# A change to a kernel

A Trainium2 kernel in raw Bass. Each change is traced through the code before it is run; then its result is given, and at the end why.

## The inputs

From the reference program:

~~~python
kernel_name = 'mk_adaln_d1_jaxref_r8_fc2da2'
_drawn_inputs = setup_inputs
def setup_inputs(seed: int=0):
    np.random.seed(seed)
    _w = jnp.asarray
    def _L0_attn_setup():
        import math
        import jax, jax.numpy as jnp
        import numpy as np
        N_HEADS = 16
        LOCAL_HEADS = 8
        GLOBAL_HEADS = N_HEADS - LOCAL_HEADS
        WINDOW = 32
        NEG_INF = -1e+30
        key = jax.random.key(seed)
        ks = jax.random.split(key, 6)
        B, S, E = (1, 512, 128)
        inp = {'hidden_states': jax.random.normal(ks[0], (B, S, E), dtype=jnp.float32), 'Wq': jax.random.normal(ks[1], (E, E), dtype=jnp.float32) * (1.0 / math.sqrt(E)), 'Wk': jax.random.normal(ks[2], (E, E), dtype=jnp.float32) * (1.0 / math.sqrt(E)), 'Wv': jax.random.normal(ks[3], (E, E), dtype=jnp.float32) * (1.0 / math.sqrt(E)), 'Wo': jax.random.normal(ks[4], (E, E), dtype=jnp.float32) * (1.0 / math.sqrt(E)), 'bo': jnp.zeros((E,), dtype=jnp.float32)}
        return inp
    _L0_attn_in = _L0_attn_setup()
    def _L0_ffn_setup():
        import jax, jax.numpy as jnp
        import numpy as np
        E = 16
        H = 128
        F = 256
        TOP_K = 1
        B, S = (2, 128)
        key = jax.random.key(seed)
        ks = jax.random.split(key, 7)
        s = 0.02
        return {'hidden_states': jax.random.normal(ks[0], (B, S, H), jnp.float32), 'w_router': jax.random.normal(ks[1], (E, H), jnp.float32) * s, 'gate_up_proj': jax.random.normal(ks[2], (E, H, 2 * F), jnp.float32) * s, 'down_proj': jax.random.normal(ks[3], (E, F, H), jnp.float32) * s, 'w_gate': jax.random.normal(ks[4], (F, H), jnp.float32) * s, 'w_up': jax.random.normal(ks[5], (F, H), jnp.float32) * s, 'w_down': jax.random.normal(ks[6], (H, F), jnp.float32) * s}
    _L0_ffn_in = _L0_ffn_setup()
    _L0_c = _w((lambda *s: np.random.randn(*s).astype(np.float32) * 0.05)(4, 128))
    _L0_wmod = _w((lambda *s: np.random.randn(*s).astype(np.float32) * 0.05)(128, 6 * 128) * 128 ** (-0.5))
    _d = {'L0_attn_hidden_states': _L0_attn_in['hidden_states'], 'L0_attn_Wq': _L0_attn_in['Wq'], 'L0_attn_Wk': _L0_attn_in['Wk'], 'L0_attn_Wv': _L0_attn_in['Wv'], 'L0_attn_Wo': _L0_attn_in['Wo'], 'L0_attn_bo': _L0_attn_in['bo'], 'L0_ffn_w_router': _L0_ffn_in['w_router'], 'L0_ffn_gate_up_proj': _L0_ffn_in['gate_up_proj'], 'L0_ffn_down_proj': _L0_ffn_in['down_proj'], 'L0_ffn_w_gate': _L0_ffn_in['w_gate'], 'L0_ffn_w_up': _L0_ffn_in['w_up'], 'L0_ffn_w_down': _L0_ffn_in['w_down'], 'L0_c': _L0_c, 'L0_wmod': _L0_wmod}
    _x0 = _d['L0_attn_hidden_states']
    _d['L0_attn_hidden_states'] = jax.random.normal(jax.random.fold_in(jax.random.key(seed), 1), (4, 1024, 128), dtype=_x0.dtype)
    del _x0
    return _d
def setup_inputs(seed=0):
    import zlib
    import numpy as np
    out = dict(_drawn_inputs(seed))
    spreads = {'L0_attn_bo': (0.0, 0.324)}
    factors = {'L0_ffn_w_router': 8.0,
     'L0_ffn_gate_up_proj': 8.0,
     'L0_ffn_down_proj': 8.0,
     'L0_ffn_w_gate': 8.0,
     'L0_ffn_w_up': 8.0,
     'L0_ffn_w_down': 8.0}
    for name, (base, spread) in spreads.items():
        noise = np.random.default_rng([zlib.crc32(name.encode()), seed]).standard_normal(out[name].shape)
        drawn = base * np.exp(spread * noise) if base else spread * noise
        out[name] = jnp.asarray(drawn.astype(out[name].dtype))
    for name, factor in factors.items():
        out[name] = (out[name] * factor).astype(out[name].dtype)
    return out
~~~

## The kernel

This version passes the check below. Parts that the changes do not touch are left out, as marked.

~~~python
from contextlib import ExitStack
import concourse.bass as bass
from concourse import mybir
F32 = mybir.dt.float32
BF16 = mybir.dt.bfloat16
I32 = mybir.dt.int32
ALU = mybir.AluOpType
ACT = mybir.ActivationFunctionType
AX = mybir.AxisListType
P = 128
B, S, E = 4, 1024, 128
TPB = S // P
NT = B * TPB
# ... lines 14 to 17 left out
NE, F = 16, 256
# ... lines 19 to 27 left out
WE = 2 * F + 2 * E
REGION = B * S + P
RW = E + 1
ONES = 1 + 0x3F80 / 2 ** 23
HALF = 512
def adaln_kernel(nc, x, wqT, wkT, wvT, woT, bo, wrT, gate_up, down, wgT, wuT, wdT, cT, wmod, out):
    ctx = ExitStack()
    with ctx:
# ... lines 36 to 43 left out
        x_sb = sb("x_sb", [P, NT, E])
# ... lines 45 to 51 left out
        mod_rows = sb("mod_rows", [P, B, 4, E])
        attn_sb = sb("attn_sb", [P, NT, E])
        dense_w = dict(wo=sb("wo", [P, E]), wr=sb("wr", [P, NE]), wg=sb("wg", [P, F]), wu=sb("wu", [P, F]),
                       wd=sb("wd", [P, 2, E]), wo_gated=sb("wo_gated", [P, B, E]),
                       wd_gated=sb("wd_gated", [P, B, 2, E]), blank=sb("blank", [P, 2 * NE, RW]))
        bo_sb = sb("bo_sb", [P, E])
        work = sb("work", [P, 31000])
        sorted_d = nc.dram_tensor("sorted_d", [NE * REGION + NE * P, RW], F32, kind="Internal").ap()
        expert_d = nc.dram_tensor("expert_d", [(NT + 2 * NE) * P, E], F32, kind="Internal").ap()
        s_setup_stored = setup(nc, sem, psum, work, x, x_sb, wqT, wkT, wvT, bo, bo_sb, cT, wmod, ident, identb, mask_qk, mask_kq,
              mask_lq, mask_lk, mod_cols, mod_rows, q_parts_d, k_parts_d, v_d)
        attention(nc, sem, psum, work, attn_sb, ident, identb, mask_qk, mask_kq, mask_lq, mask_lk, q_parts_d,
                  k_parts_d, v_d, s_setup_stored, x_sb, bo_sb, mod_rows, dense_w, woT, wrT, wgT, wuT, wdT, sorted_d)
        feed_forward(nc, sem, psum, work, x_sb, attn_sb, ident, mod_cols, mod_rows, dense_w, gate_up, down,
# ... lines 66 to 70 left out
def setup(nc, sem, psum, work, x, x_sb, wqT, wkT, wvT, bo, bo_sb, cT, wmod, ident, identb, mask_qk, mask_kq,
          mask_lq, mask_lk, mod_cols, mod_rows, q_parts_d, k_parts_d, v_d):
# ... lines 73 to 79 left out
    wq_sb, wk_sb, wv_sb = part(E), part(E), part(E)
    wmod_sb = part(6 * E)
# ... lines 82 to 88 left out
    xn = part(TPB * E).rearrange("p (t e) -> p t e", t=TPB)
# ... lines 90 to 118 left out
    with nc.Block() as block:
        @block.sync
        def _(sp):
# ... lines 122 to 124 left out
            sp.dma_start(x_sb[:, 0:TPB, :], xv[0]).then_inc(s_x0, 16)
            sp.dma_start(c_sb, cT).then_inc(s_wm, 16)
            sp.dma_start(wmod_sb, wmod).then_inc(s_wm, 16)
            for b in range(1, B):
                sp.dma_start(x_sb[:, b * TPB:(b + 1) * TPB, :], xv[b]).then_inc(s_x, 16)
            with sp.Fori(0, B) as b:
                cols = bass.ds(b * S, S)
# ... lines 132 to 136 left out
                sp.dma_start(v_d[bass.ds(b, 1)].rearrange("o p n -> (o p) n"),
# ... lines 138 to 192 left out
        def _(act):
# ... lines 194 to 232 left out
            for b in range(B):
                act.wait_ge(s_rows, b + 1)
                act.activation(mod_rows[:, b], psum[:, b % 2, :].rearrange("p (j e) -> p j e", j=4),
                               ACT.Copy).then_inc(s_rowsb, 1)
        @block.vector
        def _(dve):
            dve.sem_inc(s_rest, 4)
            set_ones(dve, 1)
            def statistics(b):
                for t in range(TPB):
                    dve.bn_stats(stats[:, t, :], x_sb[:, bass.ds(b * TPB + t, 1), :].rearrange("p o e -> p (o e)"))\
# ... lines 244 to 249 left out
                dve.tensor_scalar(ve, mv[:, :, 1], EPS, None, ALU.add).then_inc(s_ve, 1)
            def norm(b):
# ... lines 252 to 254 left out
                for t in range(TPB):
                    n = dve.tensor_scalar(xn[:, t, :], x_sb[:, bass.ds(b * TPB + t, 1), :].rearrange("p o e -> p (o e)"),
                                          mv[:, t, 0:1], rstd[:, t:t + 1], ALU.subtract, ALU.mult)
                n.then_inc(s_xn, 1)
            def copy_mod(b):
                dve.tensor_copy(mod_b, mod_cols[:, 0:2, bass.ds(b, 1)].rearrange("p j o -> p (j o)")).then_inc(s_modb, 1)
# ... lines 261 to 263 left out
            dve.tensor_scalar(c_exp, c_exp, 1.0, None, ALU.add).then_inc(s_c, 1)
# ... lines 265 to 267 left out
            dve.tensor_tensor(c_silu, c_exp, c_sb, ALU.mult).then_inc(s_c, 1)
            dve.wait_ge(s_c, 3)
            dve.tensor_copy(c_bc, c_silu.unsqueeze(2).broadcast_to([P, B, P])).then_inc(s_c, 1)
# ... lines 271 to 273 left out
            for j in (1, 3):
                dve.tensor_scalar(mod_cols[:, j, :], mod_cols[:, j, :], 1.0, None, ALU.add).then_inc(s_mod, 1)
# ... lines 276 to 280 left out
            def step(b):
                def rest_of(n, w, cols):
# ... lines 283 to 285 left out
                    dve.scalar_tensor_tensor(out=rest[:, w, cols], in0=psum[:, 2 + n, :],
                                             scalar=SCALE if w == 0 else 1.0, in1=q_parts[:, w, 0, cols],
                                             op0=ALU.mult, op1=ALU.subtract).then_inc(s_rest, 1)
# ... lines 289 to 306 left out
            dve.tensor_scalar(mod_rows[:, :, 2, :], mod_rows[:, :, 2, :], 1.0, None, ALU.add).then_inc(s_mod, 1)
        @block.tensor
        def _(pe):
            pe.wait_ge(s_wm, 32)
            pe.wait_ge(s_c, 3)
            for n, j in enumerate((0, 1, 3, 4)):
                mm = pe.matmul(psum[:, 4, n * B:(n + 1) * B], wmod_sb[:, j * E:(j + 1) * E], c_silu, start=True, stop=True)
# ... lines 314 to 343 left out
            for b in range(B):
                if b > 1:
                    pe.wait_ge(s_rowsb, b - 1)
                pe.matmul(psum[:, b % 2, :], c_bc[:, b, :], wmod_sb[:, 2 * E:6 * E], start=True, stop=True).then_inc(s_rows, 1)
# ... lines 348 to 370 left out
def slot_steps(with_next):
    steps = []
    for kb in range(TPB):
        for part in range(4 if kb < 4 else 2):
            steps.append(("score_g", kb, part))
            if part == (2 if kb < 4 else 1) and kb:
                steps += [("weigh_g", kb - 1, half) for half in range(0 if kb <= 4 else 1, 2)]
# ... lines 378 to 410 left out
def attention(nc, sem, psum, work, attn_sb, ident, identb, mask_qk, mask_kq, mask_lq, mask_lk, q_parts_d,
              k_parts_d, v_d, s_setup_stored, x_sb, bo_sb, mod_rows, dense_w, woT, wrT, wgT, wuT, wdT, sorted_d):
# ... lines 413 to 432 left out
    sign = part(B * E).rearrange("p (b m) -> p b m", b=B)
    size = part(B * E).rearrange("p (b m) -> p b m", b=B)
    s_init = sem("attention_memory_set")
    s_gates = sem("gate_steps")
# ... lines 437 to 450 left out
    s_dense_w, s_dense_steps, s_blank = sem("dense_weights_in"), sem("dense_weights_gated"), sem("blank_rows_out")
# ... lines 452 to 469 left out
    with nc.Block() as block:
        @block.sync
        def _(sp):
            def load(b, u, quad):
                h0, to = 4 * (u + NU * quad), slice(4 * quad, 4 * quad + 4)
                cols = bass.ds(b * S, S)
                def parts(of, i0, i1):
                    return of[h0:h0 + 4, i0:i1, :, cols].rearrange("h i d s -> (i d) h s")
                for r in range(NPART):
                    row = r * NPART * D
                    sp.dma_start(q_rep[u][row:row + NPART * D, to, :], parts(q_parts_d, 0, NPART)).then_inc(s_load[u][quad], 16)
                    cut = row + (NPART - r) * D
                    sp.dma_start(k_rep[u][row:cut, to, :], parts(k_parts_d, r, NPART)).then_inc(s_load[u][quad], 16)
                    if r:
                        sp.dma_start(k_rep[u][cut:row + NPART * D, to, :], parts(k_parts_d, 0, r)).then_inc(s_load[u][quad], 16)
                vals = v_d[bass.ds(b, 1)].rearrange("o p (t h w) -> (o p) t h w", t=TPB, h=H)
                sp.dma_start(v_u[u][:, :, to, :], vals[:, :, h0:h0 + 4, :]).then_inc(s_load[u][quad], 16)
            def rows(u, quad, unit):
                sp.wait_ge(s_mrows[quad], unit + 1)
                for i in range(NPART):
                    sp.dma_start(q_rep[u][KS + i:KS + i + 1, 4 * quad:4 * quad + 4, :],
                                 m_rows[quad][i * 4 * TPB:(i + 1) * 4 * TPB, :]).then_inc(s_m[quad], 16)
            sp.sem_inc(s_m[L], 16)
            load(0, 0, G)
            load(0, 0, L)
            for s, value in s_setup_stored:
                sp.wait_ge(s, value)
            for name, w in (("wo", woT), ("wr", wrT), ("wg", wgT), ("wu", wuT)):
                sp.dma_start(dense_w[name][:, :], w).then_inc(s_dense_w, 16)
            sp.dma_start(dense_w["wd"][:, :, :], wdT.rearrange("(c p) e -> p c e", p=P)).then_inc(s_dense_w, 16)
            load(0, 1, G)
            rows(0, G, 0)
            load(0, 1, L)
            sp.wait_ge(s_zero, 3)
            sp.dma_start(sorted_d[NE * REGION:, :].rearrange("(r p) e -> p r e", p=P),
                         dense_w["blank"][:, NE:2 * NE, :]).then_inc(s_blank, 16)
            def slot(b, u, s, more):
                rows(u, L, s)
                if not isinstance(b, int):
                    sp.wait_ge(s_weigh, s * STEPS + TPB + 2)
                    load(b + 1, u, G)
                if more:
                    rows(1 - u, G, s + 1)
                if not isinstance(b, int):
                    sp.wait_ge(s_weigh, s * STEPS + STEPS + 2)
                    load(b + 1, u, L)
            over_slots(sp, slot)
            sp.wait_ge(s_blank, 16)
            for quad in (G, L):
                sp.wait_ge(s_m[quad], B * NU * ROWS + 16 * quad)
        @block.gpsimd
        def _(pool):
            def split(quad, unit):
                pool.wait_ge(s_max[quad], unit + 1)
                m = maxima[quad][:, :, 0:TPB]
                n = unit * 8 + quad * 4
                pool.tensor_tensor(m_parts[quad][:, 0], zero, m, ALU.subtract).then_inc(s_split, 1)
                pool.wait_ge(s_split, n + 1)
                pool.tensor_tensor(left[quad], m, m_parts[quad][:, 0], ALU.add).then_inc(s_split, 1)
                pool.wait_ge(s_split, n + 2)
                pool.tensor_tensor(m_parts[quad][:, 1], zero, left[quad], ALU.subtract).then_inc(s_split, 1)
                pool.wait_ge(s_split, n + 3)
                pool.tensor_tensor(left[quad], left[quad], m_parts[quad][:, 1], ALU.add).then_inc(s_split, 1)
                pool.wait_ge(s_split, n + 4)
                pool.tensor_tensor(m_parts[quad][:, 2], zero, left[quad], ALU.subtract).then_inc(s_mparts[quad], 1)
            pool.memset(zero, 0.0).then_inc(s_zero, 1)
            pool.memset(dense_w["blank"][:, :, 0:E], 0.0).then_inc(s_zero, 1)
            pool.iota(dense_w["blank"][:, :, E:E + 1].bitcast(I32), pattern=[[P, 2 * NE], [0, 1]], base=NT * P,
                      channel_multiplier=1).then_inc(s_zero, 1)
            pool.wait_ge(s_zero, 3)
            for j in (0, 3):
                g = mod_rows[:, :, j, :]
                for i, (out, a, b, op) in enumerate(((sign, g, 0.0, ALU.is_ge), (sign, sign, 2.0, ALU.mult),
                                                     (sign, sign, 1.0, ALU.subtract), (size, g, sign, ALU.mult),
                                                     (size, size, 0.25, ALU.max), (g, size, sign, ALU.mult))):
                    if isinstance(b, float):
                        pool.tensor_scalar(out, a, b, None, op).then_inc(s_gates, 1)
                    else:
                        pool.tensor_tensor(out, a, b, op).then_inc(s_gates, 1)
                    pool.wait_ge(s_gates, (0 if j == 0 else 6) + i + 1)
# ... lines 550 to 555 stand in the diff
                n = 0
                for step in slot_steps(more):
                    if step[0] == "score_g":
                        _, kb, i = step
                        heads = slice(i, i + 1) if kb < 4 else slice(2 * i, 2 * i + 2)
                        diagonal = probs[kb % 2][:, heads, 0:P]
                        pool.wait_ge(s_exp, s * SCORES + n + 3)
                        pool.sem_inc(s_seen, 1)
                        pool.affine_select(out=diagonal, in_=diagonal, compare_op=ALU.is_ge, fill=0.0, base=0,
                                           pattern=[[0, heads.stop - heads.start], [1, P]],
                                           channel_multiplier=-1).then_inc(s_masked, 1)
                        n += 1
                    elif step[0] == "score_l":
                        kt = step[1]
                        to = local_weights(kt)
                        done = s * STEPS + 2 * kt
                        pool.wait_ge(s_exp, s * SCORES + n + 3)
                        pool.sem_inc(s_seen, 1)
                        pool.affine_select(out=to[:, :, 0:P], in_=to[:, :, 0:P], compare_op=ALU.is_ge, fill=0.0, base=0,
                                           pattern=[[0, 4], [1, P]], channel_multiplier=-1).then_inc(s_banded, 1)
                        pool.wait_ge(s_banded, done + 1)
                        pool.sem_inc(s_seen, 1)
                        late = to[:, :, WINDOW:min(BAND, S - kt * P)]
                        pool.affine_select(out=late, in_=late, compare_op=ALU.is_ge, fill=0.0, base=0,
                                           pattern=[[0, 4], [-1, min(BAND, S - kt * P) - WINDOW]],
                                           channel_multiplier=1).then_inc(s_banded, 1)
                        n += 1
                    elif step == MAXIMA_G[-1]:
# ... lines 584 to 600 stand in the diff
            act.sem_inc(s_out_free, 1)
            def slot(b, u, s, more):
                n = r = turned = 0
                for step in slot_steps(more):
                    if step[0] in ("max_g", "max_l", "turn_m", "turn_o"):
                        r += 1
                        turned = r if step[0] == "turn_o" else turned
                    elif step[0] in ("score_g", "score_l"):
                        kt = step[1] + (TPB if step[0] == "score_l" else 0)
                        to = probs[kt % 2] if kt < TPB else local_weights(kt - TPB)
                        bank = 2 * (n % 2)
                        act.wait_ge(s_score, s * SCORES + n + 1)
                        first = step[0] == "score_l" or step[2] == 0
                        if first:
                            act.wait_ge(s_weigh, s * STEPS + (kt + 1 if kt < TPB else 2 if kt < TPB + EARLY else TPB))
                        if step[0] == "score_l":
                            w = min(BAND, S - step[1] * P)
                            dst = to[:, :, 0:w].rearrange("p (a c) q -> p a c q", a=2)
                            src = psum[:, bank:bank + 2, 0:2 * BAND].rearrange("p a (c q) -> p a c q", c=2)[:, :, :, 0:w]
                        elif step[1] < 4:
                            cols = S - step[1] * P
                            dst = to[:, step[2], 0:cols]
                            src = psum[:, bank:bank + 2, :].rearrange("p a q -> p (a q)")[:, 0:cols]
                        else:
                            cols = S - step[1] * P
                            dst = to[:, 2 * step[2]:2 * step[2] + 2, 0:cols]
                            src = psum[:, bank:bank + 2, 0:cols]
                        act.activation(dst, src, ACT.Exp).then_inc(s_exp, 1)
                        n += 1
                    elif step[0] == "out":
                        act.wait_ge(s_weigh, s * STEPS + (step[1] + 1) * TPB + 2)
                        act.wait_ge(s_ring, RING_A + s * RING + turned)
                        act.activation(o_sb, psum[:, 6:8, :].rearrange("p a q -> p (a q)"), ACT.Copy).then_inc(s_out_free, 1)
            over_slots(act, slot)
        @block.vector
        def _(dve):
            dve.memset(psum[:, 6:8, :], 0.0).then_inc(s_init, 1)
            dve.sem_inc(s_ring_free, 2)
            def run(step, s, n, place):
                kind = step[0]
                bank = psum[:, place]
                dve.wait_ge(s_ring, n + 1)
                if kind == "max_g":
                    _, h, i = step
                    pieces, (first, by, count) = MAX_BANKS[i]
                    cols = pieces[0][2]
                    dve.tensor_reduce(maxima[G][:, h, first:first + by * (count - 1) + 1:by],
                                      bank[:, 0:count * cols].rearrange("p (c k) -> p c k", c=count), AX.X,
                                      ALU.max).then_inc(s_ring_free, 1)
                elif kind == "max_l":
                    _, h = step
                    dve.tensor_reduce(maxima[L][:, h, 0:TPB], bank.rearrange("p (t k) -> p t k", t=TPB), AX.X,
                                      ALU.max).then_inc(s_ring_free, 1)
                elif kind == "turn_m":
                    quad = step[1]
                    if s is not None:
                        dve.wait_ge(s_m[quad], (s + 1) * ROWS if quad == G else s * ROWS + 16)
                    dve.tensor_copy(m_rows[quad][0:96, :], bank.bitcast(BF16)[0:96, 0:P]).then_inc(s_mrows[quad], 1)
                    dve.wait_ge(s_mrows[quad], 1 if s is None else s + 2 - quad)
                    dve.sem_inc(s_ring_free, 1)
            def after(step, n):
                if step == ("max_g", 3, len(MAX_BANKS) - 1):
                    dve.wait_ge(s_ring_free, n + 3)
                    m = maxima[G]
                    dve.tensor_tensor(m[:, :, 4:8], m[:, :, 4:8], m[:, :, 8:12], ALU.max).then_inc(s_max[G], 1)
                elif step == ("max_l", 3):
                    dve.wait_ge(s_ring_free, n + 3)
                    dve.sem_inc(s_max[L], 1)
            assert RING_A % 2
            for n, step in enumerate(FIRST):
                run(step, None, n, first_bank(n))
                after(step, n)
            def slot(b, u, s, more):
                n = 0
                for step in slot_steps(more):
                    if step[0] in ("max_g", "max_l", "turn_m"):
                        run(step, s, RING_A + s * RING + n, ring_bank(n))
                        after(step, RING_A + s * RING + n)
                        n += 1
                    elif step[0] == "turn_o":
# ... lines 681 to 687 left out
                        dve.tensor_tensor(
                            attn_sb[:, bass.ds(b * TPB + 4 * c, 4), h0 * D:(h0 + 4) * D].rearrange("p t (h d) -> p t h d", h=4),
                            bank[:, :, :, 0:D], inv[c].unsqueeze(3).broadcast_to([P, 4, 4, D]),
                            ALU.mult).then_inc(s_ring_free, 1)
# ... lines 692 to 694 left out
        def _(pe):
# ... lines 696 to 742 left out
            def slot(b, u, s, more):
                n = r = 0
                for step in slot_steps(more):
# ... lines 746 to 775 left out
                    elif kind == "weigh_g":
                        _, kb, half = step
                        done = (4 * (kb + 1) if kb < 4 else 16 + 2 * (kb - 3))
                        pe.wait_ge(s_masked, s * SCORES_G + done)
                        if kb == 0 and half == 0:
                            pe.wait_ge(s_out_free, s * 2 + 1)
                        q0 = max(kb * P, half * HALF)
                        w = (half + 1) * HALF - q0
                        for h in range(4):
                            mm = pe.matmul(psum[32 * h:32 * h + VW, 6 + half, q0 - half * HALF:HALF], v_u[u][:, kb, h, :],
                                           probs[kb % 2][:, h, q0 - kb * P:q0 - kb * P + w], start=kb == 0,
                                           stop=kb == (3 if half == 0 else 7), skip_group_check=True)
                        if half == 1:
                            mm.then_inc(s_weigh, 1)
                    elif kind == "weigh_l":
# ... lines 791 to 795 left out
                        for half in range(2):
                            q0, q1 = max(kt * P, half * HALF), min(end, (half + 1) * HALF)
                            if q1 <= q0:
                                continue
                            first = kt == 0 or (half == 1 and kt == 3)
                            for h in range(4):
                                mm = pe.matmul(psum[32 * h:32 * h + VW, 6 + half, q0 - half * HALF:q1 - half * HALF],
# ... lines 803 to 819 left out
def feed_forward(nc, sem, psum, work, x_sb, attn_sb, ident, mod_cols, mod_rows, dense_w, gate_up, down,
# ... lines 821 to 829 left out
    dense(nc, sem, psum, x_sb, attn_sb, ident, mod_cols, mod_rows, dense_w, gate_up, down, sorted_d, w_all,
# ... lines 831 to 833 left out
    combine(nc, sem, x_sb, attn_sb, mod_rows, expert_d, out)
def dense(nc, sem, psum, x_sb, attn_sb, ident, mod_cols, mod_rows, dense_w, gate_up, down, sorted_d, w_all,
          expert, tile_row, part):
    wr, wg, wu = dense_w["wr"][:, :], dense_w["wg"][:, :], dense_w["wu"][:, :]
    wo_gated, wd_gated = dense_w["wo_gated"], dense_w["wd_gated"]
# ... lines 839 to 844 left out
    h2m, cb_row = part(HALF), part(E)
# ... lines 846 to 851 left out
    before, ones = part(P // 2).bitcast(BF16), part(P // 2).bitcast(BF16)
# ... lines 853 to 879 left out
    def half(b, c, more=0):
        return b * 2 + c + more, b + (c + more) // 2, (c + more) % 2
    def tiles_of(t, b, c):
        return t[:, bass.ds(b * TPB + 4 * c, 4), :]
# ... lines 884 to 891 left out
    def blank_tails(eng, parity):
        eng.wait_ge(s_freed, 1)
        for e in range(parity, NE, 2):
            row = eng.value_load(free_i[0:1, e:e + 1], min_val=0, max_val=NE * REGION - P)
            eng.dma_start(sorted_d[bass.ds(row, P), :], dense_w["blank"][:, e, :]).then_inc(s_tail, 16)
    with nc.Block() as block:
        @block.sync
        def _(sp):
            w_e = w_all.rearrange("p (e w) -> p e w", e=NE)
            sp.dma_start(w_e[:, :, 0:2 * F], gate_up.rearrange("e h f -> h e f")).then_inc(s_ew, 16)
            for f in range(2):
                sp.dma_start(w_e[:, :, 2 * F + f * E:2 * F + (f + 1) * E],
# ... lines 904 to 908 left out
        def _(pool):
# ... lines 910 to 919 left out
            def norm(b, c, more):
                n, _, _ = half(b, c, more)
                pool.wait_ge(s_ve, n + 1)
                pool.tensor_tensor(rstd, ve, half_neg, ALU.pow).then_inc(s_rstd, 1)
            def scale(b, c, more):
                n, _, _ = half(b, c, more)
                pool.wait_ge(s_xn, n + 1)
                pool.tensor_tensor(h2m.rearrange("p (t e) -> p t e", t=4), xn.rearrange("p (t e) -> p t e", t=4),
                                   cb_row.unsqueeze(1).broadcast_to([P, 4, E]), ALU.mult).then_inc(s_h2m, 1)
# ... lines 929 to 940 left out
            def step(b, c):
                n, _, _ = half(b, c)
# ... lines 943 to 949 left out
                for t in range(4):
                    pool.indirect_dma_start(sorted_d[:, :], bass.IndirectOffsetOnAxis(ap=pos[c][:, t:t + 1], axis=0),
# ... lines 952 to 956 left out
        def _(act):
            def copy_attn(b, c, more):
                n, b2, c2 = half(b, c, more)
# ... lines 960 to 962 left out
            def copy_attnT(b, c, more):
                n, _, _ = half(b, c, more)
# ... lines 965 to 968 left out
            def modulate(b, c, more):
                n, b2, _ = half(b, c, more)
# ... lines 971 to 981 left out
            def step(b, c):
                n, _, _ = half(b, c)
# ... lines 984 to 998 left out
        def _(dve):
# ... lines 1000 to 1004 left out
            def copy_mod(b):
                dve.tensor_copy(mod_b, mod_cols[:, 2:4, bass.ds(b, 1)].rearrange("p j o -> p (j o)")).then_inc(s_modb, 1)
            def copy_row(b):
                dve.tensor_copy(cb_row, mod_rows[:, bass.ds(b, 1), 2, :].rearrange("p o e -> p (o e)")).then_inc(s_row, 1)
            def residual(b, c, more):
                n, b2, c2 = half(b, c, more)
                x4 = tiles_of(x_sb, b2, c2)
                dve.wait_ge(s_y, n + 1)
                dve.tensor_tensor(x4, psum[:, 1, :].rearrange("p (t e) -> p t e", t=4), x4, ALU.add).then_inc(s_x2, 1)
                dve.wait_ge(s_x2, n + 1)
                dve.tensor_copy(ve, half_neg).then_inc(s_aggr, 1)
                for t in range(4):
                    dve.bn_stats(stats[:, t, :], x_sb[:, bass.ds(b2 * TPB + 4 * c2 + t, 1), :].rearrange("p o e -> p (o e)"))\
# ... lines 1018 to 1023 left out
                dve.tensor_scalar(ve, mv[:, :, 1], EPS, None, ALU.add).then_inc(s_ve, 1)
            def norm(b, c, more):
                n, b2, c2 = half(b, c, more)
# ... lines 1027 to 1030 left out
                for t in range(4):
                    st = dve.tensor_scalar(xn[:, t * E:(t + 1) * E],
                                           x_sb[:, bass.ds(b2 * TPB + 4 * c2 + t, 1), :].rearrange("p o e -> p (o e)"),
                                           mv[:, t, 0:1], rstd[:, t:t + 1], ALU.subtract, ALU.mult)
                st.then_inc(s_xn, 1)
            def make_h2(b, c, more):
                n, b2, c2 = half(b, c, more)
                dve.wait_ge(s_h2m, n + 1)
                dve.tensor_tensor(tiles_of(attn_sb, b2, c2), h2m.rearrange("p (t e) -> p t e", t=4),
                                  mod_rows[:, bass.ds(b2, 1), 1, :].broadcast_to([P, 4, E]), ALU.add).then_inc(s_h2, 1)
# ... lines 1041 to 1047 left out
            def step(b, c):
                n, _, _ = half(b, c)
# ... lines 1050 to 1055 left out
                low = lower.unsqueeze(1).broadcast_to(shape)
# ... lines 1057 to 1059 left out
                then(dve.tensor_tensor(pick, logits, top.unsqueeze(2).broadcast_to(shape), ALU.is_equal))
                then(dve.tensor_tensor(pick, pick, low, ALU.mult))
                then(dve.tensor_reduce(best, pick, AX.X, ALU.max))
                then(dve.tensor_tensor(pick, low, best.unsqueeze(2).broadcast_to(shape), ALU.is_equal))
# ... lines 1064 to 1068 left out
                dve.tensor_tensor(act_s, psum[:, 6:8, :], silu, ALU.mult).then_inc(s_act, 1)
# ... lines 1070 to 1079 left out
                dve.tensor_tensor(rows[c][:, :, 0:E], tiles_of(attn_sb, b, c),
                                  gate_of.unsqueeze(2).broadcast_to([P, 4, E]), ALU.mult).then_inc(s_rows, 1)
                dve.tensor_copy(rows[c][:, :, E:E + 1].bitcast(I32),
                                token[:, bass.ds(b * TPB + 4 * c, 4)].unsqueeze(2).bitcast(I32))
                dve.wait_ge(s_rank, n + 1)
                then(dve.tensor_tensor(placed, psum[:, 2, 4 * NE:8 * NE].rearrange("p (t e) -> p t e", t=4),
                                       free_row.unsqueeze(1).broadcast_to(shape), ALU.add))
                then(dve.tensor_tensor(placed, placed, pick, ALU.mult))
                then(dve.tensor_reduce(pos_f, placed, AX.X, ALU.add))
                dve.tensor_copy(pos[c], pos_f).then_inc(s_pos, 1)
                then(dve.tensor_reduce(added, psum[:, 2, 8 * NE:12 * NE].rearrange("p (t e) -> p e t", t=4), AX.X, ALU.add))
                then(dve.tensor_tensor(free_row, free_row, added, ALU.add))
                x4 = tiles_of(x_sb, b, c)
                dve.wait_ge(s_dn, n + 1)
                dve.tensor_tensor(x4, psum[:, 0, :].rearrange("p (t e) -> p t e", t=4), x4, ALU.add).then_inc(s_x3, 1)
# ... lines 1095 to 1106 left out
            table(dve.tensor_tensor(cmp_n, count.unsqueeze(2).broadcast_to([P, NE, NT]),
                                   steps_of.unsqueeze(1).broadcast_to([P, NE, NT]), ALU.is_gt))
            table(dve.tensor_reduce(tiles, cmp_n, AX.X, ALU.add))
            cmp_e = cmp[:, 0:NE * NE].rearrange("p (e f) -> p e f", e=NE)
            table(dve.tensor_tensor(cmp_e, tri16, tiles.unsqueeze(1).broadcast_to([P, NE, NE]), ALU.mult))
            table(dve.tensor_reduce(ends, cmp_e, AX.X, ALU.add))
            cmp_s = cmp.rearrange("p (s e) -> p s e", s=ET)
            all_ends = ends.unsqueeze(1).broadcast_to([P, ET, NE])
            table(dve.tensor_tensor(cmp_s, slots.unsqueeze(2).broadcast_to([P, ET, NE]), all_ends, ALU.is_ge))
            table(dve.tensor_reduce(expert_f, cmp_s, AX.X, ALU.add))
            table(dve.tensor_tensor(cmp_s, cmp_s, all_ends, ALU.mult))
            table(dve.tensor_reduce(start_f, cmp_s, AX.X, ALU.max))
            table(dve.tensor_tensor(start_f, slots, start_f, ALU.subtract))
            table(dve.tensor_scalar(start_f, start_f, float(P), None, ALU.mult))
            table(dve.tensor_scalar(row_f, expert_f, float(REGION), None, ALU.mult))
            table(dve.tensor_tensor(row_f, row_f, start_f, ALU.add))
# ... lines 1123 to 1126 left out
        def _(pe):
            def turn_attn(b, c, more):
                n, _, _ = half(b, c, more)
# ... lines 1130 to 1137 left out
            def project(b, c, more):
                n, b2, _ = half(b, c, more)
# ... lines 1140 to 1142 left out
                for t in range(4):
                    mm = pe.matmul(psum[:, 1, tile[t]], attnT[:, tile[t]],
                                   wo_gated[:, bass.ds(b2, 1), :].rearrange("p o e -> p (o e)"), start=True, stop=True)
                mm.then_inc(s_y, 1)
            def turn_norm(b, c, more):
                n, _, _ = half(b, c, more)
# ... lines 1149 to 1161 left out
            def step(b, c):
                n, _, _ = half(b, c)
# ... lines 1164 to 1187 left out
                for t in range(3):
                    mm = pe.matmul(psum[:, 2, (5 + t) * NE:8 * NE], ones, pick_b[:, t:t + 1, :].broadcast_to([P, 3 - t, NE]),
# ... lines 1190 to 1194 left out
                for t in range(4):
                    for f in range(2):
                        mm = pe.matmul(psum[:, 0, tile[t]], act_s[:, f, tile[t]],
                                       wd_gated[:, bass.ds(b, 1), f, :].rearrange("p o e -> p (o e)"),
# ... lines 1199 to 1201 left out
def experts(nc, sem, psum, ident, sorted_d, expert_d, w_all, expert, tile_row, part):
# ... lines 1203 to 1228 left out
    with nc.Block() as block:
        @block.sync
        def _(sp):
            def load(i, c):
                row = sp.value_load(tile_row[0:1, bass.ds(i * 8 + c, 1)], min_val=0, max_val=NE * REGION + NE * P - P)
                sp.dma_start(h_in[c % 8], sorted_d[bass.ds(row, P), :]).then_inc(s_in[c % 8], 16)
# ... lines 1235 to 1241 left out
        def _(pool):
            def step(i, c):
                wait(pool, s_yout, i, 8, c + 1)
                pool.sem_inc(s_told, 1)
                pool.indirect_dma_start(expert_d[:, :],
                                        bass.IndirectOffsetOnAxis(ap=h_in[c % 8][:, E:E + 1].bitcast(I32), axis=0),
# ... lines 1248 to 1276 left out
        def _(dve):
            def copy_weights(i, c):
                if exists(i, c):
                    e = dve.value_load(expert[0:1, bass.ds(i * 8 + c, 1)], min_val=0, max_val=NE - 1)
                    wait(dve, s_y, i, 8, c - 3)
                    dve.tensor_copy(w_tile[c % 4], w_all[:, bass.ds(e * WE, WE)]).then_inc(s_w, 1)
            def mult(i, c):
                if exists(i, c):
                    wait(dve, s_silu, i, 8, c + 1)
                    wait(dve, s_y, i, 8, c - 1)
                    dve.tensor_tensor(act_e[c % 2], psum[:, 2 + c % 2, 2 * P:4 * P], silu_e[c % 2], ALU.mult).then_inc(s_act, 1)
            def step(i, c):
                copy_weights(i, c + 3)
                mult(i, c + 1)
            for c in range(3):
                copy_weights(0, c)
            mult(0, 0)
            over_tiles(dve, step)
        @block.tensor
        def _(pe):
            def turn(i, c):
                if exists(i, c):
                    wait(pe, s_in[c % 8], i, 16, (c // 8) * 16 + 16)
                    wait(pe, s_hT, i, 8, c - 1)
                    pe.transpose(psum[:, c % 2, 0:P], h_in[c % 8][:, 0:E], ident[:, :]).then_inc(s_turn, 1)
# ... lines 1302 to 1310 left out
            def down(i, c):
                wait(pe, s_act, i, 8, c + 1)
                wait(pe, s_yout, i, 8, c - 1)
                for f in range(2):
                    mm = pe.matmul(psum[:, 4 + c % 2, 0:P], act_e[c % 2][:, f * P:(f + 1) * P],
                                   w_tile[c % 4][:, 2 * F + f * E:2 * F + (f + 1) * E], start=f == 0, stop=f == 1)
# ... lines 1317 to 1325 left out
def combine(nc, sem, x_sb, attn_sb, mod_rows, expert_d, out):
# ... lines 1327 to 1331 left out
    def gate(eng, b):
        y = attn_sb[:, b * TPB:(b + 1) * TPB, :]
        eng.wait_ge(s_got[b], 16)
        eng.tensor_tensor(y, y, mod_rows[:, b:b + 1, 3, :].broadcast_to([P, TPB, E]), ALU.mult).then_inc(s_gated[b], 1)
    with nc.Block() as block:
        @block.sync
        def _(sp):
            for b in range(B):
                sp.dma_start(attn_sb[:, b * TPB:(b + 1) * TPB, :], expert_v[:, b]).then_inc(s_got[b], 16)
            for b in range(B):
                sp.wait_ge(s_sum, b + 1)
                sp.dma_start(out_v[:, b], x_sb[:, b * TPB:(b + 1) * TPB, :]).then_inc(s_out, 16)
# ... lines 1344 to 1349 left out
        def _(dve):
            for b in range(B):
                y = attn_sb[:, b * TPB:(b + 1) * TPB, :]
                x8 = x_sb[:, b * TPB:(b + 1) * TPB, :]
# ... lines 1354 to 1356 left out
                dve.tensor_tensor(x8, x8, y, ALU.add).then_inc(s_sum, 1)
def kernel(L0_attn_hidden_states, L0_attn_Wq, L0_attn_Wk, L0_attn_Wv, L0_attn_Wo, L0_attn_bo, L0_ffn_w_router,
# ... lines 1359 to 1376 left out
    out = nc.dram_tensor("out_dram", (B, S, E), F32, kind="ExternalOutput").ap()
# ... lines 1378 to 1380 left out
~~~

## The check

Each version is built for the chip and then run in the instruction-level simulator with its race detector on. The run must end, and the outputs must be finite and agree with the reference within bounds. A version can fail by a data race, a semaphore race, a deadlock, NaN or inf, wrong values, a read of memory that it has not written, or a refusal by the build. The simulator fills memory that was never written with NaN and refuses most reads of bytes that still belong to an earlier tile.

## Change 1, to the kernel above

~~~diff
--- before.py
+++ after.py
@@ -550,6 +550,12 @@
             for b in range(B):
                 pool.tensor_tensor(size[:, b, :], mod_rows[:, b, 0, :], bo_sb[:, :], ALU.mult).then_inc(s_gates, 1)
             pool.wait_ge(s_gates, 12 + B)
+            pool.wait_ge(s_dense_w, 80)
+            for b in range(B):
+                pool.tensor_tensor(dense_w["wo_gated"][:, b], dense_w["wo"][:, :], mod_rows[:, b, 0, :],
+                                   ALU.mult).then_inc(s_dense_steps, 1)
+                pool.tensor_tensor(dense_w["wd_gated"][:, b], dense_w["wd"][:, :, :],
+                                   mod_rows[:, b, 3:4, :].broadcast_to([P, 2, E]), ALU.mult).then_inc(s_dense_steps, 1)
             split(G, 0)
             split(L, 0)
             def slot(b, u, s, more):
@@ -584,17 +590,10 @@
                         split(G, s + 1)
                     elif step == MAXIMA_L[-1]:
                         split(L, s + 1)
+                half = x_sb[:, bass.ds(b * TPB + 4 * u, 4), :]
+                pool.tensor_tensor(half, half, size[:, bass.ds(b, 1), :].broadcast_to([P, 4, E]),
+                                   ALU.add).then_inc(s_gates, 1)
             over_slots(pool, slot)
-            for b in range(B):
-                xb = x_sb[:, b * TPB:(b + 1) * TPB, :]
-                pool.tensor_tensor(xb, xb, size[:, b, :].unsqueeze(1).broadcast_to([P, TPB, E]),
-                                   ALU.add).then_inc(s_gates, 1)
-            pool.wait_ge(s_dense_w, 80)
-            for b in range(B):
-                pool.tensor_tensor(dense_w["wo_gated"][:, b], dense_w["wo"][:, :], mod_rows[:, b, 0, :],
-                                   ALU.mult).then_inc(s_dense_steps, 1)
-                pool.tensor_tensor(dense_w["wd_gated"][:, b], dense_w["wd"][:, :, :],
-                                   mod_rows[:, b, 3:4, :].broadcast_to([P, 2, E]), ALU.mult).then_inc(s_dense_steps, 1)
         @block.scalar
         def _(act):
             act.sem_inc(s_exp, 2)
~~~

### Trace

1. The diff, hunk by hunk.
   - Hunk 1, in the Pool preamble: `pool.wait_ge(s_dense_w, 80)` and the eight `wo_gated`/`wd_gated` products now come before `split(G, 0)`. They touch `dense_w`, `mod_rows` and `s_dense_steps`.
   - Hunk 2a, at the end of Pool's `slot`: an in-place add on `x_sb[:, bass.ds(b * TPB + 4 * u, 4), :]` with `size[:, bass.ds(b, 1), :]`, incrementing `s_gates`.
   - Hunk 2b, after `over_slots`: the four whole-batch adds, the wait on 80 and the products leave.

2. Could the earlier wait for 80 close a cycle? Pool now produces no `s_mparts` until five DMAs have landed. SP's order is `load(0, 0, G)`, `load(0, 0, L)`, the waits in `s_setup_stored`, then `wo`, `wr`, `wg`, `wu` and `wd`, each `then_inc(s_dense_w, 16)`: 5 × 16 = 80. Only after these come `load(0, 1, G)` and `rows(0, G, 0)`, which waits on `s_mrows[G]` and so on Pool. The setup stores belong to the previous block and need nothing from this one's Pool. SP's later `s_zero` wait for 3 is met by the memsets and iota that Pool issues first. No edge leads from the five DMAs back to Pool's split.

3. Is 80 a full count? The Trainium skill's DMA page warns that a partial value on a shared semaphore proves nothing about one transfer. Here 80 is the sum of all five, so all have landed.

4. Are the operands of the moved products final? `mod_rows[:, b, 0, :]` is rewritten at gate step 6 and j = 3 at step 12. Each step is followed by its wait, and `pool.wait_ge(s_gates, 12 + B)` = 16 precedes the products. The outputs `wo_gated` and `wd_gated` have their own `sb` storage outside `work`, and SP's blank DMA reads only `blank`. Shapes [P, E] and [P, 2, E] are unchanged, and all is SBUF, legal for Pool.

5. Does each x row get the bias once? The slot index follows `b`, `u` and `s`; SP's `B * NU * ROWS` and `h0 = 4 * (u + NU * quad)` with 16 heads in two quads give NU = 2. First slot b=0, u=0: tiles 0..3. Next u=1: 4..7. A middle one b=2, u=0: 16..19. Last b=3, u=1: 28..31. NT = 32, so coverage is exact with no overlap, if the left-out body of `over_slots` visits each pair once, as DVE's attention output also needs. The old loop added the same `size[:, b, :]` to tiles 8b..8b+7: the same sums.

6. Is the dynamic operand sound? `bass.ds` yields [P, 4, E] for x and [P, 1, E] for size, broadcast to [P, 4, E]. DVE's `make_h2` builds the same kind of operand from `mod_rows`. The peeled slot passes an integer b, and DVE's `attn_sb` write takes both forms in the same way. `half` is a fresh local of `slot`, and Pool's slot unpacks `_, kb, i`, so nothing is shadowed.

7. Is there a hazard on `x_sb` or `size` inside Pool? The Trainium skill's GPSIMD page says consecutive Pool instructions do not synchronise the eight cores. Each add reads and writes its own partitions, no tile is touched twice, and `size` was finished at the wait for 16. The neighbours are affine selects on `probs` and `local_weights(kt)` and splits on `zero`, `maxima`, `left` and `m_parts`, which are disjoint storage.

8. Does another engine touch `x_sb` now that the add runs early? In this block the printed SP code, ACT, DVE and PE lines use q, k, v, `probs`, `attn_sb` and PSUM, never `x_sb`. Setup's DVE reads lie in an earlier block. Later readers, `residual` in `dense`, come in a later block; `s_gates` and `s_dense_steps` are not passed to them, so the order rests on the block boundary for both the old last products and the new last add.

9. Semaphores: `s_gates` ends at 16 + 8 = 24 instead of 20. Its printed waits are at most 16 and all precede the slot adds on the same engine, so no wait can be met by them. `s_dense_steps` still totals 8 and no printed line waits for it. The removed wait is restated in hunk 1.

10. Forecast: the riskiest new access is the register-addressed in-place add on `x_sb` while other engines run. The disjoint tile ranges, the wait for 16 and the absence of another `x_sb` user in the printed attention lines close it. The early wait for 80 closes by SP's issue order. A pass is expected, with `over_slots` the main unseen piece.

Verdict before the run: it passes the check (chance of passing: 87 in 100).

### Result

The version passed the check.

## Why change 1 passed

A near version read memory that it had not written, or went out of bounds:

~~~text
RuntimeError: Attempt to read data for sbuf tensor wo_gated (id: 21) accessed memory that's uninitialized
~~~

From that version to this one:

~~~diff
--- before.py
+++ after.py
@@ -551,4 +551,10 @@
                 pool.tensor_tensor(size[:, b, :], mod_rows[:, b, 0, :], bo_sb[:, :], ALU.mult).then_inc(s_gates, 1)
             pool.wait_ge(s_gates, 12 + B)
+            pool.wait_ge(s_dense_w, 80)
+            for b in range(B):
+                pool.tensor_tensor(dense_w["wo_gated"][:, b], dense_w["wo"][:, :], mod_rows[:, b, 0, :],
+                                   ALU.mult).then_inc(s_dense_steps, 1)
+                pool.tensor_tensor(dense_w["wd_gated"][:, b], dense_w["wd"][:, :, :],
+                                   mod_rows[:, b, 3:4, :].broadcast_to([P, 2, E]), ALU.mult).then_inc(s_dense_steps, 1)
             split(G, 0)
             split(L, 0)
~~~

The change takes the only printed writers of `wo_gated` and `wd_gated` out of the place after `over_slots(pool, slot)`. What keeps it right is that the same eight `pool.tensor_tensor` products now stand before `split(G, 0)`, led by `pool.wait_ge(s_dense_w, 80)`.

The near version differs from this one only by lacking those lines: the wait and the two products per batch. Its run stopped with a read of `wo_gated` as "uninitialized". The message does not name the reader; the likely one is the PE matmul in `project`, which takes `wo_gated[:, bass.ds(b2, 1), :]`. That this read of never-written bytes is refused comes from the check and the message.

The wait for 80 is met without Pool's help. SP issues five loads, each `then_inc(s_dense_w, 16)`, before `rows(0, G, 0)` first waits on `s_mrows`; 5 × 16 = 80 means all five landed. The gate values are final, since `pool.wait_ge(s_gates, 12 + B)`, a wait for 16, comes first.

The per-slot bias add covers `b * TPB + 4 * u` to plus 3, so u = 0 and 1 cover each batch's eight tiles once, with the same `size` row as the removed loop.

On a chip. No chip run of this version is shown, and a pass in the simulator leaves that open.

The trace in hindsight. The forecast was right. Steps 2 to 4 decided it: the products' new place, the wait for 80 and the gate wait for 16. Step 9 recounts correctly: `s_gates` ends at 12 + 4 + 8 = 24 against 20 before, and `s_dense_steps` gets 8.

Step 5 rests on the left-out body of `over_slots`, and step 8 on left-out lines of the attention block and on the block boundary; the passing run settles both for the simulator. The trace ranked the `x_sb` add as the riskiest access, while the near run shows the cost of losing the moved products; step 4 checked their inputs and storage.

To carry over. When a change moves the block that fills a buffer to another place on the same engine, check that the writes reappear before the first reader, with the waits on their inputs, and that the moved wait can be met by work issued without that engine's later output.
